# A change to a kernel

A Trainium2 kernel in Tile for eight cores. Each change is traced through the code before it is run; then its result is given, and at the end why.

## The inputs

From the reference program:

~~~python
kernel_name = 'mk_prb_d1_jaxref_r8_6d6c79'
~~~

The reference program's inputs, by name, type and shape, before any split over the cores:

~~~text
L0_attn_x: bfloat16 [4, 1024, 128]
L0_attn_in_proj_w: bfloat16 [256, 128]
L0_attn_in_proj_b: bfloat16 [256]
L0_attn_conv_w: bfloat16 [128, 1, 4]
L0_attn_conv_b: bfloat16 [128]
L0_attn_x_proj_w: bfloat16 [96, 128]
L0_attn_x_proj_b: bfloat16 [96]
L0_attn_dt_proj_w: bfloat16 [128, 64]
L0_attn_dt_proj_b: bfloat16 [128]
L0_attn_A_log: bfloat16 [1, 16]
L0_attn_D_param: bfloat16 [128]
L0_attn_out_proj_w: bfloat16 [128, 128]
L0_attn_out_proj_b: bfloat16 [128]
L0_attn_skip_proj_w: bfloat16 [128, 128]
L0_attn_skip_proj_b: bfloat16 [128]
L0_ffn_rms_w: bfloat16 [128]
L0_ffn_gate_w: bfloat16 [8, 128]
L0_ffn_W1: bfloat16 [8, 128, 512]
L0_ffn_b1: bfloat16 [8, 512]
L0_ffn_W2: bfloat16 [8, 512, 128]
L0_ffn_b2: bfloat16 [8, 128]
~~~

## The kernel

This version passes the check below.

~~~python
import numpy as np
import ml_dtypes
import concourse.bass as bass
from concourse import mybir
from concourse.libnrt import CoreAddress, logical_to_physical_core_id, get_dma_mask_from_physical
F32 = mybir.dt.float32
BF = mybir.dt.bfloat16
F16 = mybir.dt.float16
U32 = mybir.dt.uint32
I32 = mybir.dt.int32
AF = mybir.ActivationFunctionType
ALU = mybir.AluOpType
AX = mybir.AxisListType
ENG = mybir.EngineType
def input_shard_spec():
    return {
        "L0_attn_x": (("core_a", "core_b"), None, None),
        "L0_attn_A_log": (None, "hbm"),
    }
def kernel(tc, ins, outs):
    nc = tc.nc
    V, S, G, T, Y = nc.vector, nc.scalar, nc.gpsimd, nc.tensor, nc.sync
    out = outs[0]
    x = ins["L0_attn_x"]
    NS = 8
    PAD = 3
    NB = 15
    KS = (slice(0, 4), slice(4, 7), slice(7, 8))
    TS = ((0, 512), (512, 384), (896, 128), (0, 896))
    idn = np.eye(128, dtype=np.float32)
    def table(name, a):
        return nc.inline_tensor(np.ascontiguousarray(a).astype(ml_dtypes.bfloat16), name=name)
    sel = np.zeros((128, 2, 16), np.float32)
    for jj in range(2):
        for n in range(8):
            sel[64 + 8 * jj + n, jj, n] = 1.0
            sel[80 + 8 * jj + n, jj, 8 + n] = 1.0
    cmn = np.zeros((128, 4), np.float32)
    for t in range(3):
        for k in range(3 - t):
            cmn[k, t] = 1.0
    half01 = np.zeros((128, 128), np.float32)
    half01[0:2, :] = 0.5
    rep = lambda v: np.tile(np.asarray(v, np.float32)[None, :], (128, 1))
    tabA = table("tabA", np.concatenate([idn, sel.reshape(128, 32), cmn], axis=1))
    tabB = table("tabB", np.concatenate([np.triu(np.ones((128, 128)), 1), np.ones((128, 128)), rep(8 - np.arange(8)), rep(64 * np.arange(8)), rep(np.arange(16)), 0.5 * idn, half01, idn, 0 * idn, idn], axis=1))
    with (
        tc.sbuf_pool(name="cst", bufs=1) as cst,
        tc.sbuf_pool(name="big", bufs=1) as big,
        tc.sbuf_pool(name="wk", bufs=2) as wk,
        tc.psum_pool(name="pm", bufs=2) as pm,
        tc.psum_pool(name="ph", bufs=4) as ph,
        tc.psum_pool(name="pacc", bufs=2) as pacc,
        tc.manual_schedule(),
    ):
        xa = big.tile([128, 8, 128], BF, name="xa")
        w_in = cst.tile([128, 2, 128], BF, name="w_in")
        tA = cst.tile([128, 164], BF, name="tA")
        cw = cst.tile([128, 4], BF, name="cw")
        vec = cst.tile([128, 6], BF, name="vec")
        wx = cst.tile([96, 129], BF, name="wx")
        w_dt = cst.tile([128, 64], BF, name="w_dt")
        alog = cst.tile([128, NS], BF, name="alog")
        gw = cst.tile([8, 128], BF, name="gw")
        rmsb = cst.tile([8, 128], BF, name="rmsb")
        tB = cst.tile([128, 928], BF, name="tB")
        w_os = cst.tile([128, 2, 128], BF, name="w_os")
        brow = cst.tile([128, 128], BF, name="brow")
        b1p = cst.tile([128, 512], BF, name="b1p")
        b2p = cst.tile([128, 128], BF, name="b2p")
        W1 = big.tile([128, 8, 512], BF, name="W1")
        W2 = big.tile([128, 8, 512], BF, name="W2")
        col = lambda a: a.rearrange("(p o) -> p o", o=1)
        row = lambda a: a.rearrange("(o p) -> o p", o=1)
        wz = cst.tile([128, 512], BF, name="wz")
        V.memset(wz[:], 0.0)
        V.memset(b1p[:], 0.0)
        V.memset(brow[:], 0.0)
        V.memset(b2p[:], 0.0)
        S.preload_act_table_set("exp_and_others")
        Y.dma_start(out=xa[:, 0:4, :], in_=x[0, 0:512, :].rearrange("(p k) d -> p k d", k=4))
        S.dma_start(out=w_in[:], in_=ins["L0_attn_in_proj_w"].rearrange("(a p) d -> p a d", p=128))
        S.dma_start(out=cw[:], in_=ins["L0_attn_conv_w"].rearrange("d a k -> d (a k)"))
        Y.dma_start(out=tA[:], in_=tabA[:, :])
        Y.dma_start(out=xa[:, 4:7, :], in_=x[0, 512:896, :].rearrange("(p k) d -> p k d", k=3))
        Y.dma_start(out=xa[:, 7:8, :], in_=x[0, 896:1024, :].rearrange("(p k) d -> p k d", k=1))
        S.dma_start(out=alog[:], in_=ins["L0_attn_A_log"].rearrange("a n -> (a n)").partition_broadcast(128))
        Y.dma_start(out=vec[:, 0:2], in_=ins["L0_attn_in_proj_b"].rearrange("(a p) -> p a", p=128))
        Y.dma_start(out=vec[:, 2:3], in_=col(ins["L0_attn_conv_b"]))
        Y.dma_start(out=w_dt[:], in_=ins["L0_attn_dt_proj_w"][:, :])
        Y.dma_start(out=wx[:, 0:128], in_=ins["L0_attn_x_proj_w"][:, :])
        Y.dma_start(out=wx[:, 128:129], in_=col(ins["L0_attn_x_proj_b"]))
        Y.dma_start(out=vec[:, 3:4], in_=col(ins["L0_attn_dt_proj_b"]))
        Y.dma_start(out=tB[:], in_=tabB[:, :])
        Y.dma_start(out=vec[:, 4:5], in_=col(ins["L0_attn_D_param"]))
        Y.dma_start(out=vec[:, 5:6], in_=col(ins["L0_ffn_rms_w"]))
        for h in range(2):
            Y.dma_start(out=W1[:, 4 * h:4 * h + 4, :], in_=ins["L0_ffn_W1"][4 * h:4 * h + 4, :, :].rearrange("e d f -> d e f"))
        Y.dma_start(out=b1p[0:8, :], in_=ins["L0_ffn_b1"][:, :])
        Y.dma_start(out=b2p[0:8, :], in_=ins["L0_ffn_b2"][:, :])
        Y.dma_start(out=w_os[:, 0, :], in_=ins["L0_attn_out_proj_w"][:, :])
        Y.dma_start(out=w_os[:, 1, :], in_=ins["L0_attn_skip_proj_w"][:, :])
        Y.dma_start(out=brow[0:1, :], in_=row(ins["L0_attn_out_proj_b"]))
        Y.dma_start(out=brow[1:2, :], in_=row(ins["L0_attn_skip_proj_b"]))
        jy = Y.partition_id()
        ident = tA[:, 0:128]
        selt = tA[0:96, 128:160].rearrange("p (j n) -> p j n", j=2)
        cm = tA[0:3, 160:163]
        ustr, onesm, rv, m64, i16 = tB[:, 0:128], tB[:, 128:256], tB[:, 256:264], tB[:, 264:272], tB[:, 272:288]
        ihalf, h01 = tB[:, 288:416], tB[:, 416:544]
        t3 = tB[:, 544:928].rearrange("p (a m) -> p a m", a=3)
        pwarm = pm.tile([128, 512], F32, name="pwarm", tag="m")
        def warm(n):
            for _ in range(n):
                T.matmul(out=pwarm[:], lhsT=wz[:, 0:128], rhs=wz[:], start=True, stop=True)
        warm(5)
        jt = T.partition_id() % 2
        jg = G.partition_id() % 2
        warm(2)
        xnT = big.tile([128, PAD + 1024], BF, name="xnT")
        G.memset(xnT[:, 0:PAD], 0.0)
        mhalf = cst.tile([128, 4], F32, name="mhalf")
        G.memset(mhalf[:], -0.5)
        one = cst.tile([128, 128], BF, name="one")
        G.memset(one[:], 1.0)
        G.dma_start(out=gw[:], in_=ins["L0_ffn_gate_w"][:, :])
        G.dma_start(out=rmsb[:], in_=ins["L0_ffn_rms_w"][:].partition_broadcast(8))
        io = cst.tile([128, 64 * NB], F16, name="io")
        G.iota(io[:], pattern=[[1, 64 * NB]], base=0, channel_multiplier=0, allow_small_or_imprecise_dtypes=True)
        pidx = cst.tile([128, 1], F32, name="pidx")
        G.iota(pidx[:], pattern=[[0, 1]], base=0, channel_multiplier=1, allow_small_or_imprecise_dtypes=True)
        mv = cst.tile([128, 8, 2], F32, name="mv")
        rs = cst.tile([128, 8], F32, name="rs")
        xn = big.tile([128, 8, 128], BF, name="xn")
        cwf = cst.tile([128, 4], F32, name="cwf")
        vecf = cst.tile([128, 6], F32, name="vecf")
        aneg = cst.tile([128, NS], F32, name="aneg")
        wk4 = cst.tile([128, 4, 128], BF, name="wk4")
        wT = cst.tile([128, 5, 128], BF, name="wT")
        xrT = big.tile([128, 4, 128], BF, name="xrT")
        xc = big.tile([128, 1024], BF, name="xc")
        sres = big.tile([128, 1024], BF, name="sres")
        dl = big.tile([128, 1024], F32, name="dl")
        u = big.tile([128, 1024], BF, name="u")
        a = big.tile([128, NS, 1024], F32, name="a")
        dbu = big.tile([128, NS, 1024], BF, name="dbu")
        hst = big.tile([128, NS, 1024], BF, name="hst")
        send = big.tile([128, 8, 128], BF, name="send")
        got = big.tile([128, 8, 1024], BF, name="got")
        bcd = nc.dram_tensor("bcd", [16, 1024], BF)
        bcs = big.tile([128, 16, 1024], BF, name="bcs")
        bcv = [cst.tile([16, 512], BF, name=f"bcv{h}") for h in range(2)]
        def stats(h):
            st = wk.tile([128, 4, 6], F32, name=f"st{h}", tag="st")
            for q in range(4):
                V.bn_stats(out=st[:, q, :], in_=xa[:, 4 * h + q, :])
            for q in range(4):
                V.bn_aggr(out=mv[:, 4 * h + q, :], in_=st[:, q, :])
            sl = slice(4 * h, 4 * h + 4)
            V.tensor_scalar(out=rs[:, sl], in0=mv[:, sl, 1], scalar1=1e-5, scalar2=None, op0=ALU.add)
            G.tensor_tensor(out=rs[:, sl], in0=rs[:, sl], in1=mhalf[:], op=ALU.pow)
        def norm1(h, q, e):
            i = 4 * h + q
            e.tensor_scalar(out=xn[:, i, :], in0=xa[:, i, :], scalar1=mv[:, i, 0:1], scalar2=rs[:, i:i + 1], op0=ALU.subtract, op1=ALU.mult)
        def turn(h):
            pt = pm.tile([128, 4, 128], BF, name=f"pt{h}", tag="m")
            for q in range(4):
                T.transpose(out=pt[:, q, :], in_=xn[:, 4 * h + q, :], identity=ident)
            return pt
        def silu(h, z):
            S.activation(out=xc[:, 512 * h:512 * h + 512], in_=z[:], func=AF.Silu, bias=bconv[:, 0:1])
        def presid(h):
            b = PAD + 512 * h
            prs = ph.tile([128, 512], F32, name=f"prs{h}", tag="hp")
            T.matmul(out=prs[:], lhsT=wT[:, 4, :], rhs=xnT[:, b:b + 512], start=True, stop=True)
            return prs
        def resid(h, prs):
            S.activation(out=sres[:, 512 * h:512 * h + 512], in_=prs[:], func=AF.Silu, bias=vecf[:, 1:2])
        def pdt(h, pool, tag):
            p = pool.tile([128, 512], F32, name=f"pdt{h}", tag=tag)
            T.matmul(out=p[:], lhsT=wcT[:], rhs=xc[:, 512 * h:512 * h + 512], start=True, stop=True)
            return p
        def softplus(h, p):
            S.activation(out=dl[:, 512 * h:512 * h + 512], in_=p[:], func=AF.Softplus, bias=bdt[:, 0:1])
        def prows(h):
            pb = pacc.tile([16, 512], F32, name=f"pb{h}", tag="yp")
            T.matmul(out=pb[:], lhsT=wbT[:], rhs=xc[:, 512 * h:512 * h + 512], start=True, stop=True)
            return pb
        def spread_rows(n0, w, t0, L):
            Y.dma_start(out=bcs[:, n0:n0 + w, t0:t0 + L], in_=bcd[n0:n0 + w, t0:t0 + L].partition_broadcast(128))
        def spread_row(n, h):
            Y.dma_start(out=bcs[:, n, 512 * h:512 * h + 512], in_=bcv[h][n:n + 1, :].unsqueeze(1).broadcast_to([1, 128, 512]))
        def decay(n, c):
            t0, L = TS[c]
            sl = slice(t0, t0 + L)
            S.activation(out=a[:, n, sl], in_=dl[:, sl], func=AF.Exp, scale=aneg[:, n:n + 1])
        def pre(c, n0, n1, e):
            t0, L = TS[c]
            sl = slice(t0, t0 + L)
            ub = u[:, sl].unsqueeze(1).broadcast_to([128, n1 - n0, L])
            e.tensor_tensor(out=dbu[:, n0:n1, sl], in0=bcs[:, n0:n1, sl], in1=ub, op=ALU.mult)
        ptx = ph.tile([128, 5, 128], BF, name="ptx", tag="hp")
        for k in range(4):
            T.transpose(out=ptx[:, k, :], in_=xa[:, bass.ds(4 * jt + k, 1), :].rearrange("p o d -> p (o d)"), identity=ident)
        stats(0)
        gf = cst.tile([8, 128], F32, name="gf")
        ghl = cst.tile([8, 2, 128], BF, name="ghl")
        G.tensor_tensor(out=gf[:], in0=gw[:], in1=rmsb[:], op=ALU.mult)
        V.tensor_copy(out=cwf[:], in_=cw[:])
        for k in range(4):
            S.activation(out=wk4[:, k, :], in_=w_in[:, 0, :], func=AF.Copy, scale=cwf[:, k:k + 1])
        S.activation(out=aneg[:], in_=alog[:], func=AF.Exp)
        pw = ph.tile([128, 6, 128], BF, name="pw", tag="hp")
        T.transpose(out=pw[:, 4, :], in_=w_in[:, 1, :], identity=ident)
        for k in range(4):
            T.transpose(out=pw[:, k, :], in_=wk4[:, k, :], identity=ident)
        stats(1)
        S.copy(out=wT[:], in_=pw[:, 0:5, :])
        for q in range(4):
            norm1(0, q, V)
        pt0 = turn(0)
        pq = ph.tile([128, 512], F32, name="pq", tag="hp")
        pqb = pacc.tile([128, 1024], BF, name="pqb", tag="yp")
        wbT = cst.tile([128, 16], BF, name="wbT")
        bbc = cst.tile([16, 1], F32, name="bbc")
        wdT = cst.tile([64, 128], BF, name="wdT")
        wcT = cst.tile([128, 128], BF, name="wcT")
        bdt = cst.tile([128, 1], F32, name="bdt")
        sj = selt[:, bass.ds(jt, 1), :].rearrange("p o n -> p (o n)")
        cs = cst.tile([128, 1], F32, name="cs")
        nbw = cst.tile([128, 3], BF, name="nbw")
        bconv = cst.tile([128, 1], F32, name="bconv")
        nbT = cst.tile([3, 128], BF, name="nbT")
        xo = xnT[:, PAD:PAD + 512].rearrange("d (p k) -> d k p", k=4)
        V.tensor_copy(out=vecf[:, 0:3], in_=vec[:, 0:3])
        V.tensor_scalar(out=nbw[:], in0=cwf[:, 0:3], scalar1=vecf[:, 0:1], scalar2=-1.0, op0=ALU.mult, op1=ALU.mult)
        T.transpose(out=pqb[0:3, 128:256], in_=nbw[:, :], identity=ident)
        T.transpose(out=pqb[0:64, 0:128], in_=w_dt[:, :], identity=ident)
        T.matmul(out=pq[:, 0:16], lhsT=wx[:, 0:128], rhs=sj, start=True, stop=True)
        T.matmul(out=pq[0:16, 16:17], lhsT=sj, rhs=wx[:, 128:129], start=True, stop=True)
        V.tensor_copy(out=xo[:], in_=pt0[:])
        norm1(1, 3, V)
        norm1(1, 2, V)
        norm1(1, 1, V)
        norm1(1, 0, G)
        G.tensor_copy(out=ghl[:, 0, :], in_=gf[:])
        G.tensor_tensor(out=ghl[:, 1, :], in0=gf[:], in1=ghl[:, 0, :], op=ALU.subtract)
        S.preload_act_table_set("silu_and_others")
        S.copy(out=nbT[:], in_=pqb[0:3, 128:256])
        S.copy(out=wdT[:], in_=pqb[0:64, 0:128])
        S.copy(out=xrT[:], in_=ptx[:, 0:4, :])
        pt1 = ph.tile([128, 4, 128], BF, name="pt1", tag="hp")
        z0 = pm.tile([128, 512], F32, name="z0", tag="m")
        for k in range(4):
            T.matmul(out=z0[:], lhsT=wT[:, k, :], rhs=xnT[:, PAD - 3 + k:PAD + 509 + k], start=(k == 0), stop=False)
            if k == 1:
                for q in (3, 2, 0, 1):
                    T.transpose(out=pt1[:, q, :], in_=xn[:, 4 + q, :], identity=ident)
                for i in range(2):
                    T.transpose(out=pqb[:, 256 + 8 * i:264 + 8 * i], in_=ghl[:, i, :], identity=ident[0:8, 0:8])
        T.matmul(out=z0[:, 0:3], lhsT=nbT[:], rhs=cm, start=False, stop=True)
        prs0 = presid(0)
        V.reduce_sum(out=cs[:], in_=cwf[:], axis=AX.X)
        V.tensor_copy(out=wbT[:], in_=pq[:, 0:16])
        V.scalar_tensor_tensor(out=bconv[:], in0=cs[:], scalar=vecf[:, 0:1], in1=vecf[:, 2:3], op0=ALU.mult, op1=ALU.add)
        V.tensor_copy(out=bbc[:], in_=pq[0:16, 16:17])
        x1 = lambda c: xnT[:, PAD + TS[c][0]:PAD + TS[c][0] + TS[c][1]].rearrange("d (p k) -> d k p", k=TS[c][1] // 128)
        V.tensor_copy(out=x1(2), in_=pt1[:, 3:4, :])
        gT = cst.tile([128, 16], BF, name="gT")
        V.tensor_copy(out=gT[:], in_=pqb[:, 256:272])
        V.tensor_copy(out=x1(1), in_=pt1[:, 0:3, :])
        V.tensor_copy(out=vecf[:, 3:6], in_=vec[:, 3:6])
        silu(0, z0)
        resid(0, prs0)
        pg = pacc.tile([128, 5, 8], F32, name="pg", tag="yp")
        for m in range(5):
            for i in range(2):
                T.matmul(out=pg[:, m, :], lhsT=xrT[:, m, :] if m < 4 else one[:], rhs=gT[:, 8 * i:8 * i + 8], start=(i == 0), stop=(i == 1))
        z1 = ph.tile([128, 512], F32, name="z1", tag="hp")
        for k in range(4):
            T.matmul(out=z1[:], lhsT=wT[:, k, :], rhs=xnT[:, PAD + 509 + k:PAD + 1021 + k], start=(k == 0), stop=(k == 3))
            if k == 1:
                pb0 = prows(0)
                S.activation(out=bcv[0][:], in_=pb0[:], func=AF.Identity, bias=bbc[:, 0:1])
        pc = pm.tile([128, 512], F32, name="pc", tag="m")
        T.matmul(out=pc[:, 0:128], lhsT=wx[0:64, 0:128], rhs=wdT[:], start=True, stop=True)
        T.matmul(out=pc[:, 128:129], lhsT=wdT[:], rhs=wx[0:64, 128:129], start=True, stop=True)
        silu(1, z1)
        S.preload_act_table_set("softplus")
        G.tensor_scalar(out=aneg[:], in0=aneg[:], scalar1=-1.0, scalar2=None, op0=ALU.mult)
        own = bass.ds(4 * jg, 4)
        nm = cst.tile([128, 4], F32, name="nm")
        G.tensor_scalar(out=nm[:], in0=mv[:, own, 0], scalar1=-1.0, scalar2=None, op0=ALU.mult)
        ms = cst.tile([128, 4], F32, name="ms")
        G.tensor_tensor(out=ms[:], in0=rs[:, own], in1=rs[:, own], op=ALU.mult)
        G.tensor_tensor(out=ms[:], in0=ms[:], in1=mv[:, own, 1], op=ALU.mult)
        r2 = cst.tile([128, 4], F32, name="r2")
        G.tensor_scalar(out=r2[:], in0=ms[:], scalar1=1e-6, scalar2=None, op0=ALU.add)
        G.tensor_tensor(out=r2[:], in0=r2[:], in1=mhalf[:], op=ALU.pow)
        rf = cst.tile([128, 4], F32, name="rf")
        G.tensor_tensor(out=rf[:], in0=rs[:, own], in1=r2[:], op=ALU.mult)
        xnr = big.tile([128, 4, 128], BF, name="xnr")
        G.tensor_tensor(out=xnr[:], in0=xn[:, own, :], in1=r2[:].unsqueeze(2).broadcast_to([128, 4, 128]), op=ALU.mult)
        pwarm = ph.tile([128, 512], F32, name="pwarm2", tag="hp")
        diagD = cst.tile([128, 128], BF, name="diagD")
        G.tensor_scalar(out=diagD[:], in0=ihalf, scalar1=vecf[:, 4:5], scalar2=None, op0=ALU.mult)
        lg = cst.tile([128, 4, 8], F32, name="lg")
        lm = cst.tile([128, 4, 8], F32, name="lm")
        V.tensor_tensor(out=lm[:], in0=pg[:, 4:5, :].broadcast_to([128, 4, 8]), in1=nm[:].unsqueeze(2).broadcast_to([128, 4, 8]), op=ALU.mult)
        V.tensor_tensor(out=lg[:], in0=lm[:], in1=pg[:, 0:4, :], op=ALU.add)
        mx = cst.tile([128, 4], F32, name="mx")
        V.reduce_max(out=mx[:], in_=lg[:], axis=AX.X)
        b8 = lambda t: t[:].unsqueeze(2).broadcast_to([128, 4, 8])
        oh = cst.tile([128, 4, 8], F32, name="oh")
        rvb = rv.unsqueeze(1).broadcast_to([128, 4, 8])
        V.tensor_tensor(out=oh[:], in0=lg[:], in1=b8(mx), op=ALU.is_equal)
        V.tensor_tensor(out=lg[:], in0=lg[:], in1=b8(mx), op=ALU.subtract)
        V.tensor_tensor(out=oh[:], in0=oh[:], in1=rvb, op=ALU.mult)
        m2 = cst.tile([128, 4], F32, name="m2")
        V.reduce_max(out=m2[:], in_=oh[:], axis=AX.X)
        G.tensor_tensor(out=lg[:], in0=lg[:], in1=b8(rf), op=ALU.mult)
        ohb = cst.tile([128, 4, 8], BF, name="ohb")
        V.tensor_tensor(out=ohb[:], in0=rvb, in1=b8(m2), op=ALU.is_equal)
        V.tensor_copy(out=wcT[:], in_=pc[:, 0:128])
        V.tensor_tensor(out=bdt[:], in0=pc[:, 128:129], in1=vecf[:, 3:4], op=ALU.add)
        pr = pacc.tile([128, 5, 8], F32, name="pr", tag="yp")
        T.matmul(out=pr[:], lhsT=wz[:, 0:128], rhs=wz[:, 0:40], start=True, stop=False)
        T.matmul(out=pr[:, 0:4, :], lhsT=ustr, rhs=ohb[:], start=False, stop=False)
        for g in range(4):
            T.matmul(out=pr[:, g + 1:5, :], lhsT=onesm, rhs=ohb[:, g:g + 1, :].broadcast_to([128, 4 - g, 8]), start=False, stop=(g == 3))
        pdt0 = pdt(0, pm, "m")
        pb1 = prows(1)
        pdt1 = pdt(1, ph, "hp")
        softplus(0, pdt0)
        softplus(1, pdt1)
        S.preload_act_table_set("exp_and_others")
        decay(0, 0)
        decay(1, 0)
        for _ in range(5):
            T.matmul(out=pwarm[:], lhsT=wz[:, 0:128], rhs=wz[:], start=True, stop=True)
        nbm = cst.tile([128, 8, 8], F32, name="nbm")
        V.tensor_tensor(out=nbm[:], in0=pr[:, 4, :].unsqueeze(2).broadcast_to([128, 8, 8]), in1=m64.unsqueeze(1).broadcast_to([128, 8, 8]), op=ALU.is_gt)
        nb = cst.tile([128, 8], F32, name="nb")
        V.reduce_sum(out=nb[:], in_=nbm[:], axis=AX.X)
        ci = cst.tile([128, 8], F32, name="ci")
        V.tensor_tensor_scan(out=ci[:], data0=onesm[:, 0:8], data1=nb[:], initial=0.0, op0=ALU.mult, op1=ALU.add)
        bex = cst.tile([128, 8], F32, name="bex")
        V.tensor_tensor(out=bex[:], in0=ci[:], in1=nb[:], op=ALU.subtract)
        V.tensor_scalar(out=bcv[1][:], in0=pb1[:], scalar1=bbc[:, 0:1], scalar2=None, op0=ALU.add)
        W2r = ins["L0_ffn_W2"].rearrange("e (p a) d -> p e (a d)", a=4)
        Y.dma_start(out=W2[:, 0:4, :], in_=W2r[:, 0:4, :])
        Y.dma_start(out=bcd[:, 0:512], in_=bcv[0][:])
        spread_row(0, 0)
        spread_row(1, 0)
        spread_rows(2, 2, 0, 512)
        Y.dma_start(out=bcd[:, 512:1024], in_=bcv[1][:])
        spread_row(0, 1)
        spread_row(1, 1)
        spread_rows(8, 2, 0, 512)
        spread_rows(2, 2, 512, 512)
        spread_rows(4, 2, 0, 1024)
        spread_rows(8, 2, 512, 512)
        spread_rows(6, 2, 0, 1024)
        Y.dma_start(out=W2[:, 4:8, :], in_=W2r[:, 4:8, :])
        spread_rows(10, 2, 0, 1024)
        spread_rows(12, 2, 0, 1024)
        spread_rows(14, 2, 0, 1024)
        cmp = cst.tile([128, 16, 8], F32, name="cmp")
        V.tensor_tensor(out=cmp[:], in0=i16.unsqueeze(2).broadcast_to([128, 16, 8]), in1=ci[:].unsqueeze(1).broadcast_to([128, 16, 8]), op=ALU.is_ge)
        ps = cst.tile([128, 4, 8], F32, name="ps")
        V.scalar_tensor_tensor(out=ps[:], in0=bex[:].unsqueeze(1).broadcast_to([128, 4, 8]), scalar=64.0, in1=pr[:, 0:4, :], op0=ALU.mult, op1=ALU.add)
        eb = cst.tile([128, 16], F32, name="eb")
        V.reduce_sum(out=eb[:], in_=cmp[:], axis=AX.X)
        V.tensor_tensor(out=ps[:], in0=ps[:], in1=ohb[:], op=ALU.mult)
        ebi = cst.tile([128, 16], I32, name="ebi")
        V.tensor_scalar(out=ebi[:], in0=eb[:], scalar1=7.0, scalar2=None, op0=ALU.min)
        pos = cst.tile([128, 4], F32, name="pos")
        V.reduce_sum(out=pos[:], in_=ps[:], axis=AX.X)
        ohs = cst.tile([128, 16], BF, name="ohs")
        V.tensor_scalar(out=ohs[:], in0=eb[:], scalar1=7.0, scalar2=pidx[:, 0:1], op0=ALU.min, op1=ALU.is_equal)
        gp = big.tile([128, 7, 128], BF, name="gp")
        G.memset(gp[:].bitcast(U32), 0)
        G.memset(got[:, :, 896:1024].bitcast(U32), 0)
        G.tensor_tensor(out=u[:, 0:512], in0=dl[:, 0:512], in1=xc[:, 0:512], op=ALU.mult)
        G.tensor_tensor(out=u[:, 512:1024], in0=dl[:, 512:1024], in1=xc[:, 512:1024], op=ALU.mult)
        P = big.tile([128, 4, 64 * NB], BF, name="P")
        for g in range(4):
            V.tensor_scalar(out=P[:, g, :], in0=io[:], scalar1=pos[:, g:g + 1], scalar2=None, op0=ALU.is_equal)
        pre(0, 1, 2, G)
        posi = cst.tile([128, 4], I32, name="posi")
        G.tensor_copy(out=posi[:], in_=pos[:])
        sm = cst.tile([128, 4], F32, name="sm")
        dsc = big.tile([128, 5, 128], BF, name="dsc")
        pre(0, 0, 1, V)
        def scan(c, n0, n1):
            t0, L = TS[c]
            for n in range(n0, n1):
                init = 0.0 if t0 == 0 else hst[:, n, t0 - 1:t0]
                V.tensor_tensor_scan(out=hst[:, n, t0:t0 + L], data0=a[:, n, t0:t0 + L], data1=dbu[:, n, t0:t0 + L], initial=init, op0=ALU.mult, op1=ALU.add)
        HB = ((0, 8), (8, 7))
        xg = big.tile([128, 64 * NB], BF, name="xg")
        pxgs = []
        for b0, nbk in HB:
            sl = slice(64 * b0, 64 * (b0 + nbk))
            pxg = ph.tile([128, 64 * nbk], F32, name=f"pxg{b0}", tag="hp")
            for g in range(4):
                T.matmul(out=pxg[:], lhsT=xnr[:, g, :], rhs=P[:, g, sl], start=(g == 0), stop=(g == 3))
            pxgs.append((sl, pxg))
        scan(0, 0, 2)
        for i in range(2):
            decay(i, 1)
            S.activation(out=xg[:, pxgs[i][0]], in_=pxgs[i][1][:], func=AF.Copy, scale=vecf[:, 5:6])
        S.activation(out=lg[:], in_=lg[:], func=AF.Exp)
        for n in range(2, 5):
            decay(n, 3)
        S.preload_act_table_set("silu_and_others")
        _, ev = nc.values_load_multi_w_load_instructions(ebi[0:1, 0:NB], engines=[ENG.PE], min_val=0, max_val=7, skip_runtime_bounds_check_because="clamped to 7 by the min above")
        W1v = W1[:].rearrange("d e (p a) -> d e a p", a=4)
        b1v = b1p[:].rearrange("e (p a) -> e a p", a=4)
        hsb = big.tile([128, 4, 64 * NB], BF, name="hsb")
        ysb = big.tile([64, 16, 128], BF, name="ysb")
        y2d = nc.dram_tensor("y2d", [64 * NB, 128], BF)
        def up(hf, q):
            b0, nbk = HB[hf]
            pool, tag = {4: (pacc, "yp"), 5: (pacc, "yp"), 6: (pm, "m")}.get(4 * hf + q, (ph, "hp"))
            hp = pool.tile([128, 64 * nbk], F32, name="hp", tag=tag)
            T.matmul(out=hp[:], lhsT=b1v[:, q, :], rhs=ohs[:, b0:b0 + nbk].unsqueeze(2).broadcast_to([128, nbk, 64]), start=True, stop=False)
            for b in range(nbk):
                T.matmul(out=hp[:, 64 * b:64 * b + 64], lhsT=W1v[:, bass.ds(ev[b0 + b], 1), q, :].rearrange("d o p -> d (o p)"), rhs=xg[:, 64 * (b0 + b):64 * (b0 + b + 1)], start=False, stop=(b == nbk - 1))
            S.activation(out=hsb[:, q, 64 * b0:64 * (b0 + nbk)], in_=hp[:], func=AF.Silu)
        y2s = {}
        def down(b):
            i, k = b // 4, b % 4
            if k == 0:
                y2s[i] = ph.tile([64, 4, 128], F32, name=f"y2{i}", tag="hp")
            o = y2s[i][:, k, :]
            T.matmul(out=o, lhsT=ohs[:, b:b + 1].broadcast_to([128, 64]), rhs=b2p[:], start=True, stop=False)
            for q in range(4):
                T.matmul(out=o, lhsT=hsb[:, q, 64 * b:64 * b + 64], rhs=W2[:, bass.ds(ev[b], 1), 128 * q:128 * q + 128].rearrange("f o d -> f (o d)"), start=False, stop=(q == 3))
            if k == 3 or b == NB - 1:
                S.copy(out=ysb[:, 4 * i:4 * i + k + 1, :], in_=y2s[i][:, 0:k + 1, :])
                Y.dma_start(out=y2d[256 * i:256 * i + 64 * (k + 1), :].rearrange("(g p) d -> p g d", p=64), in_=ysb[:, 4 * i:4 * i + k + 1, :])
        def post(c, n0, n1, e):
            t0, L = TS[c]
            e.tensor_tensor(out=dbu[:, n0:n1, t0:t0 + L], in0=hst[:, n0:n1, t0:t0 + L], in1=bcs[:, 8 + n0:8 + n1, t0:t0 + L], op=ALU.mult)
        def y0(c, pool, tag):
            t0, L = TS[c]
            yp = pool.tile([128, L], F32, name=f"yp{c}", tag=tag)
            T.matmul(out=yp[:], lhsT=diagD[:], rhs=xc[:, t0:t0 + L], start=True, stop=False)
            return yp
        def ysum(c, n0, n1, yp):
            for n in range(n0, n1):
                T.matmul(out=yp[:], lhsT=ident, rhs=dbu[:, n, TS[c][0]:TS[c][0] + TS[c][1]], start=False, stop=(n == NS - 1))
        ygs, pos_ = {}, {}
        def gated(c, yp, e):
            t0, L = TS[c]
            yg = cst.tile([128, L], BF, name=f"yg{c}")
            e.tensor_tensor(out=yg[:], in0=yp[:], in1=sres[:, t0:t0 + L], op=ALU.mult)
            ygs[c] = yg
        def po_begin(c, pool, tag):
            t0, L = TS[c]
            sl = KS[c]
            K = sl.stop - sl.start
            xk = xnT[:, PAD + t0:PAD + t0 + L].rearrange("d (p k) -> d k p", k=K)
            po = pool.tile([128, K, 128], F32, name=f"po{c}", tag=tag)
            T.matmul(out=po[:], lhsT=ihalf, rhs=xa[:, sl, :], start=True, stop=False)
            T.matmul(out=po[:], lhsT=h01, rhs=brow[:].unsqueeze(1).broadcast_to([128, K, 128]), start=False, stop=False)
            for k in range(K):
                T.matmul(out=po[:, k, :], lhsT=xk[:, k, :], rhs=wT2[:, 1, :], start=False, stop=False)
            pos_[c] = po
        def po_ffn(c, o, k0, k1):
            g0 = KS[c].start % 4
            for k in range(k0, k1):
                T.matmul(out=o[:, k - k0, :], lhsT=dsc[:, 4 if c == 2 else g0 + k, :], rhs=ffg[:, g0 + k, :], start=False, stop=False)
        def po_ssm(c, last):
            K = KS[c].stop - KS[c].start
            yk = ygs[c][:].rearrange("d (p k) -> d k p", k=K)
            for k in range(K):
                T.matmul(out=pos_[c][:, k, :], lhsT=yk[:, k, :], rhs=wT2[:, 0, :], start=False, stop=(last and k == K - 1))
        pre(0, 2, 4, G)
        pre(1, 2, 4, G)
        for n0 in (4, 6):
            pre(3, n0, n0 + 2, G)
        pw2 = pm.tile([128, 2, 128], BF, name="pw2", tag="m")
        for i in range(2):
            T.transpose(out=pw2[:, i, :], in_=w_os[:, i, :], identity=ident)
        wT2 = cst.tile([128, 2, 128], BF, name="wT2")
        for hf in range(2):
            for q in range(4):
                up(hf, q)
        S.preload_act_table_set("exp_and_others")
        pre(1, 0, 2, V)
        post(0, 0, 2, V)
        scan(1, 0, 2)
        V.reduce_sum(out=sm[:], in_=lg[:], axis=AX.X)
        scan(3, 2, 3)
        post(1, 0, 2, V)
        V.reciprocal(out=sm[:], in_=sm[:])
        scan(3, 3, 5)
        post(3, 4, 5, V)
        pre(2, 6, 8, V)
        decay(5, 3)
        for b in range(4):
            down(b)
        scan(3, 5, 6)
        post(3, 5, 6, V)
        for b in range(4, 12):
            down(b)
            if b == 7:
                decay(6, 3)
        decay(7, 3)
        for b in range(12, NB):
            down(b)
        S.copy(out=wT2[:, 0, :], in_=pw2[:, 0, :])
        S.mul(out=wT2[:, 1, :], in_=pw2[:, 1, :], mul=0.5)
        for n in range(6):
            decay(n, 2)
        for n in range(6, 8):
            decay(n, 2)
        post(3, 2, 4, G)
        pre(2, 0, 6, G)
        G.tensor_tensor(out=dsc[:, 0:4, :], in0=ident.unsqueeze(1).broadcast_to([128, 4, 128]), in1=sm[:].unsqueeze(2).broadcast_to([128, 4, 128]), op=ALU.mult)
        G.tensor_tensor(out=dsc[:, 4:5, :], in0=t3[:, bass.ds(jg + 1, 1), :], in1=sm[:, 3:4].unsqueeze(2).broadcast_to([128, 1, 128]), op=ALU.mult)
        scan(0, 6, 8)
        post(0, 6, 8, V)
        scan(1, 6, 8)
        ffg = big.tile([128, 4, 128], BF, name="ffg")
        for g in range(4):
            G.indirect_dma_start(out=ffg[:, g, :], out_offset=None, in_=y2d[:, :], in_offset=bass.IndirectOffsetOnAxis(ap=posi[:, g:g + 1], axis=0))
        yps = [y0(0, pacc, "yp")]
        for n0 in (0, 4, 2):
            ysum(0, n0, n0 + 2, yps[0])
        prs1 = presid(1)
        yps.append(y0(1, pacc, "yp"))
        ysum(1, 0, 5, yps[1])
        ysum(0, 6, 8, yps[0])
        po_begin(0, pm, "m")
        ysum(1, 5, 6, yps[1])
        ys0 = cst.tile([128, TS[0][1]], BF, name="ys0")
        S.copy(out=ys0[:], in_=yps[0][:])
        S.preload_act_table_set("silu_and_others")
        resid(1, prs1)
        def route(arm, r, to):
            tgt = logical_to_physical_core_id(arm.logical - r + to, 0)
            ca = CoreAddress.from_physical(tgt)
            return dict(pid=ca.pnc, routing_id=ca.rid, dma_engine_mask=get_dma_mask_from_physical(arm.pa.phys, tgt))
        def engines(arm, r, frm):
            src = logical_to_physical_core_id(arm.logical - r + frm, 0)
            return bin(get_dma_mask_from_physical(src, arm.pa.phys)).count("1")
        flat = lambda t: t.rearrange("p k d -> p (k d)")
        gsl = [slice(128 * k.start, 128 * k.stop) for k in KS]
        part = [cst.tile([128, KS[c].stop - KS[c].start, 128], BF, name=f"part{c}") for c in range(2)]
        with tc.collective(replica_groups=[list(range(8))], shared_outs=[got[:], gp[:]], sems=8) as cc:
            gated(0, ys0, V)
            po_ssm(0, True)
            S.copy(out=part[0][:], in_=pos_[0][:])
            post(1, 6, 8, V)
            ysum(1, 6, 8, yps[1])
            scan(2, 0, 2)
            gated(1, yps[1], V)
            po_begin(1, pm, "m")
            po_ssm(1, True)
            S.copy(out=part[1][:], in_=pos_[1][:])
            po_begin(2, ph, "hp")
            yps.append(y0(2, ph, "hp"))
            poB = ph.tile([128, 2, 128], F32, name="poB", tag="hp")
            last = ((0, pos_[0][:, 0:2, :], 0, 2), (0, poB, 2, 4), (1, pos_[1], 0, 3))
            def mine(c, o, k0, k1, t, start):
                T.matmul(out=o[:, 0:k1 - k0, :], lhsT=ident, rhs=t, start=start, stop=not start)
            for c, o, k0, k1 in last[0:2]:
                mine(c, o, k0, k1, part[c][:, k0:k1, :], True)
                po_ffn(c, o, k0, min(k1, 3))
            for arm in tc.SwitchCoreId([ENG.Pool], n=128):
                r = arm.logical % 8
                c, to = (0, r - 1) if r % 2 else (1, r + 1)
                cc.remote_dma(flat(gp[:, KS[c], :]), flat(part[c][:]), remote_sem=cc.sems[c], **route(arm, r, to))
                cc.wait_inc(cc.sems[1 - c], engines(arm, r, to), acquire=[gp[:, KS[1 - c], :]])
            scan(2, 2, 5)
            post(2, 0, 4, V)
            scan(2, 5, 8)
            post(2, 4, 7, V)
            post(2, 7, 8, V)
            for i in (0, 2, 1):
                c, o, k0, k1 = last[i]
                g0 = KS[c].start
                if k1 == 4:
                    T.matmul(out=o[:, 1, :], lhsT=dsc[:, 3, :], rhs=ffg[:, 3, :], start=False, stop=False)
                if i == 2:
                    mine(1, o, 0, 3, part[1][:], True)
                    po_ffn(1, o, 0, 3)
                mine(c, o, k0, k1, gp[:, g0 + k0:g0 + k1, :], False)
                S.copy(out=send[:, g0 + k0:g0 + k1, :], in_=o[:, 0:k1 - k0, :])
            po_ffn(2, pos_[2], 0, 1)
            ysum(2, 0, 8, yps[2])
            gated(2, yps[2], V)
            po_ssm(2, True)
            V.tensor_copy(out=send[:, KS[2], :], in_=pos_[2][:])
            PC = (slice(0, 2), slice(2, 4), KS[1], KS[2])
            pcol = [slice(128 * k.start, 128 * k.stop) for k in PC]
            for arm in tc.SwitchCoreId([ENG.Pool], n=128):
                r = arm.logical % 8
                if r:
                    for i in ((2, 3) if r % 2 else (0, 1, 3)):
                        cc.remote_dma(got[:, r, pcol[i]], flat(send[:, PC[i], :]), remote_sem=cc.sems[4 + i if i > 1 and r > 3 else 2 + i], **route(arm, r, 0))
                else:
                    for m, i, frm in ((2, 0, (2, 4, 6)), (4, 2, (1, 3)), (3, 1, (2, 4, 6)), (6, 2, (5, 7)), (5, 3, (1, 2, 3)), (7, 3, (4, 5, 6, 7))):
                        cc.wait_inc(cc.sems[m], sum(engines(arm, r, f) for f in frm), acquire=[got[:, f, pcol[i]] for f in frm])
        gq = got[:].rearrange("p (b h) t -> p b h t", h=2)
        fin = cst.tile([128, 4, 128], BF, name="fin")
        V.tensor_tensor(out=fin[:, 0, :], in0=send[:, 7, :], in1=got[:, 1, gsl[2]], op=ALU.add)
        V.tensor_tensor(out=fin[:, 1, :], in0=got[:, 2, gsl[2]], in1=got[:, 3, gsl[2]], op=ALU.add)
        V.tensor_tensor(out=fin[:, 2:4, :], in0=gq[:, 2:4, 0, gsl[2]], in1=gq[:, 2:4, 1, gsl[2]], op=ALU.add)
        for arm in tc.Switch({ENG.SP: 7 - jy}, n=8):
            if arm != 7:
                continue
            oc = lambda b, c: out[b, TS[c][0]:TS[c][0] + TS[c][1], :].rearrange("b (p k) d -> p b (k d)", k=TS[c][1] // 128)
            Y.dma_start(out=oc(slice(0, 1), 0), in_=flat(send[:, KS[0], :]).unsqueeze(1))
            def half0(h):
                o0 = out[1:4, 0:512, :].rearrange("b (p k) d -> p b k d", k=4)
                Y.dma_start(out=o0[:, :, 2 * h:2 * h + 2, :], in_=gq[:, 1:4, 0, pcol[h]].rearrange("p b (k d) -> p b k d", k=2))
            def half1(b):
                Y.dma_start(out=oc(slice(b, b + 2), 1), in_=gq[:, b:b + 2, 1, gsl[1]])
            half0(0)
            half1(0)
            half0(1)
            half1(2)
            Y.dma_start(out=oc(slice(0, 4), 2), in_=fin[:])
~~~

## The check

Each version is built for the chip and then run in the instruction-level simulator with its race detector on. The run must end, and the outputs must be finite and agree with the reference within bounds. A version can fail by a data race, a semaphore race, a deadlock, NaN or inf, wrong values, a read of memory that it has not written, or a refusal by the build. The simulator fills memory that was never written with NaN and refuses most reads of bytes that still belong to an earlier tile. Tile gives a tile its slot at its first write; tiles of one tag take their slots in the order in which the code first writes them, while other ready work may be reordered; a deadlock over slots is found when the kernel is built. The race detector takes semaphore waits and drains, with what follows from them, as order. Queue order serves between TensorE's matmuls and transposes, except in the row-tile case below; on another engine it does not order a compute instruction's write after an earlier compute instruction's read, whatever the distance. It also counts as data races, when nothing orders them, two engines on one PSUM bank and 32-partition quadrant, reads included; two matmuls from different row tiles of one tiling mode into one bank and quadrant; and two Pool instructions in which different Q7 cores both read or both write the same 16 partitions, the cores being counted from each operand's start partition. A wait on an engine's compute instruction covers its earlier compute instructions. Most reads of SBUF or PSUM bytes last written under another tensor's name are refused, padding included.

## Change 1, to the kernel above

~~~diff
--- before.py
+++ after.py
@@ -503,6 +503,7 @@
         for b in range(4):
             down(b)
         scan(3, 5, 6)
+        scan(0, 6, 7)
         post(3, 5, 6, V)
         for b in range(4, 12):
             down(b)
@@ -521,7 +522,7 @@
         pre(2, 0, 6, G)
         G.tensor_tensor(out=dsc[:, 0:4, :], in0=ident.unsqueeze(1).broadcast_to([128, 4, 128]), in1=sm[:].unsqueeze(2).broadcast_to([128, 4, 128]), op=ALU.mult)
         G.tensor_tensor(out=dsc[:, 4:5, :], in0=t3[:, bass.ds(jg + 1, 1), :], in1=sm[:, 3:4].unsqueeze(2).broadcast_to([128, 1, 128]), op=ALU.mult)
-        scan(0, 6, 8)
+        scan(0, 7, 8)
         post(0, 6, 8, V)
         scan(1, 6, 8)
         ffg = big.tile([128, 4, 128], BF, name="ffg")
@@ -573,8 +574,8 @@
             for arm in tc.SwitchCoreId([ENG.Pool], n=128):
                 r = arm.logical % 8
                 c, to = (0, r - 1) if r % 2 else (1, r + 1)
-                cc.remote_dma(flat(gp[:, KS[c], :]), flat(part[c][:]), remote_sem=cc.sems[c], **route(arm, r, to))
-                cc.wait_inc(cc.sems[1 - c], engines(arm, r, to), acquire=[gp[:, KS[1 - c], :]])
+                cc.remote_dma(flat(gp[:, KS[c], :]), flat(part[c][:]), remote_sem=cc.sems[0], **route(arm, r, to))
+                cc.wait_inc(cc.sems[0], engines(arm, r, to), acquire=[gp[:, KS[1 - c], :]])
             scan(2, 2, 5)
             post(2, 0, 4, V)
             scan(2, 5, 8)
@@ -601,9 +602,9 @@
                 r = arm.logical % 8
                 if r:
                     for i in ((2, 3) if r % 2 else (0, 1, 3)):
-                        cc.remote_dma(got[:, r, pcol[i]], flat(send[:, PC[i], :]), remote_sem=cc.sems[4 + i if i > 1 and r > 3 else 2 + i], **route(arm, r, 0))
+                        cc.remote_dma(got[:, r, pcol[i]], flat(send[:, PC[i], :]), remote_sem=cc.sems[4 + i if i and r > 3 else 1 + i], **route(arm, r, 0))
                 else:
-                    for m, i, frm in ((2, 0, (2, 4, 6)), (4, 2, (1, 3)), (3, 1, (2, 4, 6)), (6, 2, (5, 7)), (5, 3, (1, 2, 3)), (7, 3, (4, 5, 6, 7))):
+                    for m, i, frm in ((1, 0, (2, 4, 6)), (3, 2, (1, 3)), (2, 1, (2,)), (5, 1, (4, 6)), (6, 2, (5, 7)), (4, 3, (1, 2, 3)), (7, 3, (4, 5, 6, 7))):
                         cc.wait_inc(cc.sems[m], sum(engines(arm, r, f) for f in frm), acquire=[got[:, f, pcol[i]] for f in frm])
         gq = got[:].rearrange("p (b h) t -> p b h t", h=2)
         fin = cst.tile([128, 4, 128], BF, name="fin")
@@ -615,13 +616,14 @@
                 continue
             oc = lambda b, c: out[b, TS[c][0]:TS[c][0] + TS[c][1], :].rearrange("b (p k) d -> p b (k d)", k=TS[c][1] // 128)
             Y.dma_start(out=oc(slice(0, 1), 0), in_=flat(send[:, KS[0], :]).unsqueeze(1))
-            def half0(h):
-                o0 = out[1:4, 0:512, :].rearrange("b (p k) d -> p b k d", k=4)
-                Y.dma_start(out=o0[:, :, 2 * h:2 * h + 2, :], in_=gq[:, 1:4, 0, pcol[h]].rearrange("p b (k d) -> p b k d", k=2))
+            def half0(h, b0, b1):
+                o0 = out[b0:b1, 0:512, :].rearrange("b (p k) d -> p b k d", k=4)
+                Y.dma_start(out=o0[:, :, 2 * h:2 * h + 2, :], in_=gq[:, b0:b1, 0, pcol[h]].rearrange("p b (k d) -> p b k d", k=2))
             def half1(b):
                 Y.dma_start(out=oc(slice(b, b + 2), 1), in_=gq[:, b:b + 2, 1, gsl[1]])
-            half0(0)
+            half0(0, 1, 4)
             half1(0)
-            half0(1)
+            half0(1, 1, 2)
+            half0(1, 2, 4)
             half1(2)
             Y.dma_start(out=oc(slice(0, 4), 2), in_=fin[:])
~~~

### Trace

**Step 1. The hunks in order.**
- Hunk 1 adds `scan(0, 6, 7)` after `scan(3, 5, 6)`. It reads `a[:, 6, 0:512]` and `dbu[:, 6, 0:512]`, and writes `hst[:, 6, 0:512]`, on the Vector engine.
- Hunk 2 narrows the later `scan(0, 6, 8)` to `scan(0, 7, 8)`.
- Hunk 3 moves both directions of the pair exchange onto `cc.sems[0]`.
- Hunk 4 renumbers the gather semaphores for senders and core 0, and splits piece 1 over two semaphores.
- Hunk 5 gives `half0` a range of batches and issues its second half as `half0(1, 1, 2)` and `half0(1, 2, 4)`. No pool tag or PSUM bank changes.

**Step 2. Operands of the moved scan.** With c=0, `TS[0]` is (0, 512), so t0=0, L=512 and `init` is 0.0. The instruction is `V.tensor_tensor_scan(out=hst[:, 6, 0:512], data0=a[:, 6, 0:512], data1=dbu[:, 6, 0:512], initial=0.0, ...)`. All operands are in SBUF and start at partition 0, and the same instruction was issued before at a later place. Its form is legal. What remains is who has written each input by this place in the code.

**Step 3. Who writes `dbu[:, 6, 0:512]`?** `for n0 in (4, 6): pre(3, n0, n0 + 2, G)` stands before the `up` loops. Its trip n0=6 covers rows 6 and 7 over `TS[3]` = (0, 896), so columns 0 to 511 of row 6 are written earlier in the code. The Pool write and Vector read are on different engines, and the framework tracks this dependency. The `post(0, 6, 8, V)` that overwrites these bytes still stands after both scans. This input is in order.

**Step 4. Who writes `a[:, 6, 0:512]`?** The only writer of `a` is `decay`, through `S.activation(out=a[:, n, sl], ...)`. Its calls in code order are:
- `decay(0, 0)` and `decay(1, 0)`: rows 0 and 1, columns 0 to 511.
- `decay(i, 1)` for i=0,1: rows 0 and 1, columns 512 to 895.
- `for n in range(2, 5): decay(n, 3)`: rows 2, 3 and 4, columns 0 to 895.
- `decay(5, 3)`, just before `for b in range(4): down(b)`: row 5.
- `if b == 7: decay(6, 3)`, inside `for b in range(4, 12)`: row 6.
- `decay(7, 3)` after that loop, then `decay(n, 2)` for columns 896 to 1023.

The new line stands after `scan(3, 5, 6)` and before `post(3, 5, 6, V)`. The loop `for b in range(4, 12)` opens only after that `post`. When the new scan is traced, rows 0 to 5 of `a` have been written and row 6 has not.

**Step 5. Could a dependency make the scan wait for the later `decay(6, 3)`?** Dependencies come from the access history in code order. At the new scan there is no earlier write to row 6 to depend on. When `decay(6, 3)` comes, it is a write after this read, so the edge points the other way: the ScalarE write waits for the Vector read. So nothing printed moves the scan beyond that write. The read comes first on every schedule.

**Step 6. What do the bytes hold?** `a` is `big.tile([128, NS, 1024], F32, name="a")` in a pool with `bufs=1`, under its own name. No memset touches it, unlike `gp` and `got[:, :, 896:1024]`. The slot exists already, since `decay(0, 0)` wrote row 0, so the tile itself is live. Row 6 is simply never written, and the simulator holds NaN there. The scan would multiply the running state by NaN at column 0, and `hst[:, 6, 0:512]` would be NaN. Nothing recomputes that row for c=0: the later call is only `scan(0, 7, 8)`. `post(0, 6, 8, V)` and `ysum(0, 6, 8, yps[0])` would carry it into the outputs. The finding is a certain read of never-written SBUF.

**Step 7. Hunk 3: can one semaphore serve both directions?** Odd r sends piece 0 to r-1, and even r sends piece 1 to r+1. Core 0 receives one message, from core 1; core 1 receives one, from core 0; core 7 receives one, from core 6. Each core's `sems[0]` is raised only by its partner and waited for by `engines(arm, r, to)`, with that same partner as source. The gather starts at semaphore 1, so no other printed increment reaches 0.

**Step 8. Hunk 4, by hand.** The sender rule is `4 + i if i and r > 3 else 1 + i`.
- r=2 uses i=0,1,3 on semaphores 1,2,4.
- r=4 and r=6 use 1,5,7.
- r=1 and r=3 use i=2,3 on 3,4.
- r=5 and r=7 use 6,7.

Core 0 waits on 1 from (2,4,6), 3 from (1,3), 2 from (2), 5 from (4,6), 6 from (5,7), 4 from (1,2,3) and 7 from (4,5,6,7). Every set of senders matches its wait, and the highest index, 7, is within `sems=8`. The Trainium skill's page on DMA says only a full count means that all data has landed; these waits take the full sum of engines on each semaphore.

**Step 9. Hunk 5.** `half0(0, 1, 4)` covers batches 1 to 3 for k=0,1. `half0(1, 1, 2)` covers batch 1, and `half0(1, 2, 4)` covers batches 2 and 3, for k=2,3. Source `gq[:, b, 0, ...]` is core 2b, so cores 2, 4 and 6 are covered once each, with no overlap in `out`. The shapes agree, including a batch count of 1.

**Step 10. Weighing.** The communication and output hunks trace clean. The moved scan reads `a[:, 6, 0:512]` before its only writer, in code order and so on every schedule. It is not expected to surface as a race, because the later write is ordered behind the read. The expected first failure is the read of unwritten memory, with NaN as its consequence further on.

Verdict before the run: it reads memory that it has not written, or goes out of bounds (chance of passing: 3 in 100).

### Result

The version read memory that it had not written, or went out of bounds.

~~~text
concourse.bass_interp.WorkerFailure: Worker process crashed during simulation: 1 (exit code 1), 2 (exit code 1), 3 (exit code 1), 4 (exit code 1), 5 (exit code 1), 6 (exit code 1), 7 (exit code 1), 8 (exit code 1)
Worker 1 raised RuntimeError: Attempt to read data for sbuf tensor a_200 (id: 42) accessed memory that's uninitialized
(The other workers' errors are in this exception's `raised`, and on stderr.)
~~~

## Trying a fix

Steps 4 to 6 found this fault: worker 1's uninitialized `a_200` is `a`, whose row 6 the added `scan(0, 6, 7)` reads before `decay(6, 3)`. The scan must follow that call; placing it there keeps the split and the ScalarE order.

~~~diff
--- before.py
+++ after.py
@@ -504,5 +504,4 @@
             down(b)
         scan(3, 5, 6)
-        scan(0, 6, 7)
         post(3, 5, 6, V)
         for b in range(4, 12):
@@ -510,4 +509,5 @@
             if b == 7:
                 decay(6, 3)
+                scan(0, 6, 7)
         decay(7, 3)
         for b in range(12, NB):
~~~

Row 6 of `a` is written by `decay(6, 3)`, and of `dbu` by `pre(3, 6, 8, G)`, before the moved scan, so Tile makes the scan wait for both. It still precedes `scan(0, 7, 8)` and `post(0, 6, 8, V)`. No tile or slot is added. What remains is a hidden fault in the semaphore regrouping or the split output DMA; every sender set matches its wait there, so a pass is likely. Chance of passing: 91 in 100.

The patched version passed the check.

The run confirms that the read of row 6 was the only fault the check met; the patched version was not run on a chip. The patch cures it but gives up the early place: Vector's order is again that of the kernel before the change. Putting `decay(6, 3)` beside `decay(5, 3)` would have kept it, untested. Hunks 3 to 5 passed together; none was tested alone.

## Why change 1 failed

The rule comes from the language and the check together: dependencies follow code order, so a read traced before its writer gets no wait on it, and the checker refuses most reads of never-written bytes, this Vector scan's among them. Before the change, `scan(0, 6, 8)` stood after every `decay` of its rows.

By the code a chip would be harmed as well: `hst[:, 6, 0:512]` would be wrong, and with it `post(0, 6, 8, V)` and `scan(1, 6, 8)`, which starts from `hst[:, 6, 511:512]`. What values result was not run.

The trace in hindsight. Steps 4 and 5 decided it and hold: the list of `decay` calls in code order, and the direction of the edge to the later write. The counts hold on a recount: semaphores 1 to 7 in the gather with senders matching waits, and cores 2, 4 and 6 covered once per half. The patched version keeps hunks 3, 4 and 5, so the shared `sems[0]`, the new numbering and the split `half0` pass together in the simulator. No step rested on left-out lines.

To carry over. When a change moves a read earlier, list every writer of each slice it reads, loop conditions such as `if b == 7` included. Check that each writer whose values the read needs still stands above the new place in code order. A writer that overwrites the slice afterwards, as `post(0, 6, 8, V)` does to `dbu`, belongs below it.
